# A change to a kernel

A Trainium2 kernel in Tile. Each change is traced through the code before it is run; then its result is given, and at the end why.

## The inputs

From the reference program:

~~~python
kernel_name = 'mk_conv_preact_d4_conv_nchw32_f53d75'
~~~

The reference program's inputs, by name, type and shape:

~~~text
x: float32 [8, 32, 256, 256]
L0_conv_w1: float32 [32, 32, 3, 3]
L0_conv_b1: float32 [32]
L0_conv_g1: float32 [32]
L0_conv_beta1: float32 [32]
L0_conv_w2: float32 [32, 32, 3, 3]
L0_conv_b2: float32 [32]
L0_conv_g2: float32 [32]
L0_conv_beta2: float32 [32]
L1_conv_t_grid: float32 [1, 256]
L1_conv_x_grid: float32 [1, 256]
L1_conv_wp1r: float32 [32, 32, 4]
L1_conv_wp1i: float32 [32, 32, 4]
L1_conv_wp2r: float32 [32, 32, 4]
L1_conv_wp2i: float32 [32, 32, 4]
L1_conv_wrr: float32 [32, 32, 4, 4]
L1_conv_wri: float32 [32, 32, 4, 4]
L2_conv_pn_g: float32 [32]
L2_conv_pn_b: float32 [32]
L2_conv_k1_ln_g: float32 [16]
L2_conv_k1_ln_b: float32 [16]
L2_conv_k1_ws: float32 [16, 128]
L2_conv_k1_wb: float32 [16, 16]
L2_conv_k1_bb: float32 [16]
L2_conv_k2_ln_g: float32 [16]
L2_conv_k2_ln_b: float32 [16]
L2_conv_k2_ws: float32 [16, 128]
L2_conv_k2_wb: float32 [16, 16]
L2_conv_k2_bb: float32 [16]
L2_conv_k3_ln_g: float32 [32]
L2_conv_k3_ln_b: float32 [32]
L2_conv_k3_ws: float32 [32, 256]
L2_conv_k3_wb: float32 [32, 32]
L2_conv_k3_bb: float32 [32]
L2_conv_k4_ln_g: float32 [32]
L2_conv_k4_ln_b: float32 [32]
L2_conv_k4_ws: float32 [32, 256]
L2_conv_k4_wb: float32 [32, 32]
L2_conv_k4_bb: float32 [32]
~~~

## The kernel

This version passes the check below. Parts that the changes do not touch are left out, as marked.

~~~python
import math
from contextlib import ExitStack
import numpy as np
import concourse.bass as bass
import concourse.tile as tile
from concourse import mybir
from concourse._compat import with_exitstack
F32 = mybir.dt.float32
AF = mybir.ActivationFunctionType
ALU = mybir.AluOpType
AX = mybir.AxisListType
PSUM = bass.MemoryType.PSUM
DRAM = bass.MemoryType.DRAM
P = 128
NB = 8
NC = 32
H = W = 256
RB = 64
NPIX = RB * W
FD = 512
M1 = M2 = 4
SUB = 128
NGRID = 8
GN_EPS = 1e-5
BN_EPS = 1e-5
LN_EPS = 1e-5
NORM_EPS = 1e-5
CLIP = float(np.float32(1.0 - 1e-5))
RADIUS = float(np.arctanh(np.float64(np.float32(1.0 - 1e-4))))
ROUND = 1.5 * 2.0**23
LOG_SET = "natural_log_exp_and_others"
class Ctx:
    def __init__(self, tc, ins, const, stat):
        self.tc = tc
        self.nc = tc.nc
        self.ins = ins
        self.const = const
        self.stat = stat
        self.kept = {}
    def keep(self, name, pool=None):
        if name not in self.kept:
            src = self.ins[name]
            t = (pool or self.const).tile(list(src.shape), F32, name=f"k_{name}", tag=f"k_{name}", bufs=1)
            self.nc.sync.dma_start(t[:], src)
            if pool is not None:
                return t
            self.kept[name] = t
        return self.kept[name]
    def fill(self, name, value):
        if name not in self.kept:
            t = self.const.tile([P, 1], F32, name=f"f_{name}", tag=f"f_{name}")
            self.nc.gpsimd.memset(t[:], value)
            self.kept[name] = t
        return self.kept[name]
# ... lines 55 to 62 stand in the diff
def combine_stats(cx, psum, mv, avg, eps, scale, bias):
    nc = cx.nc
    s = lambda tag: cx.stat.tile([P, 1], F32, name=tag, tag=f"cs_{tag}", bufs=2)
    pm = psum.tile([P, 2, FD], F32, name="pm", tag="q")
    nc.tensor.matmul(pm[:, 0, 0:1], avg[:], mv[:, 0:1], start=True, stop=True)
    d, q, m, v = s("d"), s("q"), s("m"), s("v")
    nc.vector.tensor_copy(m[:], pm[:, 0, 0:1])
    nc.vector.tensor_tensor(d[:], mv[:, 0:1], m[:], ALU.subtract)
    nc.vector.scalar_tensor_tensor(q[:], d[:], d[:], mv[:, 1:2], ALU.mult, ALU.add)
    nc.tensor.matmul(pm[:, 1, 0:1], avg[:], q[:], start=True, stop=True)
    nc.vector.tensor_copy(v[:], pm[:, 1, 0:1])
    rsqrt_col(cx, scale, v[:], eps, "c")
    nc.vector.scalar_tensor_tensor(bias, m[:], -1.0, scale, ALU.mult, ALU.mult)
def flat(ap):
    return ap.rearrange("p a b -> p (a b)")
def cut_factor(cx, work, psum, sq, n):
    nc = cx.nc
    ones = cx.keep("ones32")
    pq = psum.tile([P, 2, FD], F32, name="pq", tag="q")
    for t in range(n // FD):
        nc.tensor.matmul(pq[:, t, :], ones[:], sq[:, t * FD : (t + 1) * FD], start=True, stop=True)
    s = work.tile([P, 2 * FD], F32, name="cut", tag="cut")
    nc.vector.tensor_scalar(s[:, :n], flat(pq)[:, :n], 1.0 / RADIUS**2, 1.0, ALU.mult, ALU.max)
    nc.scalar.activation(s[:, :n], s[:, :n], AF.Ln)
    nc.scalar.activation(s[:, :n], s[:, :n], AF.Exp, scale=-0.5)
    return s
def conv_and_cut(cx, work, psum, pad, wconv, bias, out_dram, bn):
    nc = cx.nc
    HP = P // 2
    for g in range(16):
        acc = psum.tile([P, 2, FD], F32, name="acc", tag="acc")
        for tap in range(9):
            dy, dx = divmod(tap, 3)
            for i in range(2):
                rows = slice(i * HP, (i + 1) * HP)
                for t in range(2):
                    r = 4 * g + 2 * t + dy
                    nc.tensor.matmul(
                        acc[t * HP : (t + 1) * HP, i, :],
                        wconv[rows, tap, rows],
                        pad[rows, r : r + 2, dx : dx + W],
# ... lines 104 to 106 left out
        sq = work.tile([P, 2 * FD], F32, name="sq", tag="sq", bufs=4)
# ... lines 108 to 125 left out
def artanh_over(cx, work, psum, squares):
    nc = cx.nc
    gather = cx.keep("gather")
    q = psum.tile([P, 2, FD], F32, name="pn", tag="q")
    for t, sq in enumerate(squares):
# ... lines 131 to 134 left out
    ln, w, f, p, z = (nt(x) for x in ("ln", "w", "f", "p", "z"))
# ... lines 136 to 154 left out
def first_pass(cx, x, v1):
    nc = cx.nc
    bn = cx.stat.tile([P, NB * 32, 6], F32, name="bn", tag="bn")
    vec = cx.keep("vec0")
    spread, halo, g8 = cx.keep("spread"), cx.keep("halo"), cx.keep("avg_gn")
    nc.scalar.preload_act_table_set(LOG_SET)
    with (
        cx.tc.tile_pool(name="padA", bufs=2) as padp,
        cx.tc.tile_pool(name="workA", bufs=2) as work,
        cx.tc.tile_pool(name="psA", bufs=2, space=PSUM) as psum,
    ):
        wconv = cx.keep("cw1", padp)
        for b in range(NB):
# ... lines 168 to 177 left out
            gs = cx.stat.tile([P, 32, 6], F32, name="gs", tag="gs", bufs=2)
            for t in range(32):
                nc.vector.bn_stats(gs[:, t, :], pad[:, 1 + 2 * t : 3 + 2 * t, 1 : W + 1])
            mv = cx.stat.tile([P, 2], F32, name="mv", tag="mv", bufs=2)
# ... lines 182 to 184 left out
            sc, nb = sb[:, 0:1], sb[:, 1:2]
            edge = pad[:, 0 : RB + 2 : RB + 1, 1 : W + 1]
            sq = work.tile([P, 2 * FD], F32, name="sq", tag="sq", bufs=4)
# ... lines 188 to 199 left out
            for g in range(4):
                squares = []
                for i in range(4):
                    r = 1 + 16 * g + 4 * i
                    rows = pad[:, r : r + 4, 1 : W + 1]
                    sq = work.tile([P, 2 * FD], F32, name="sq", tag="sq", bufs=4)
# ... lines 206 to 211 left out
                for i in range(4):
                    r = 1 + 16 * g + 4 * i
                    rows = pad[:, r : r + 4, 1 : W + 1]
# ... lines 215 to 226 left out
def batch_norm(cx, bn, gamma, beta, tag):
    nc = cx.nc
    mv = cx.stat.tile([P, 2], F32, name="bmv", tag=f"bmv{tag}")
    nc.vector.bn_aggr(mv[:], bn[:])
    sb = cx.stat.tile([P, 2], F32, name="bsb", tag=f"bsb{tag}")
    with cx.tc.tile_pool(name=f"psBN{tag}", bufs=1, space=PSUM) as psum:
# ... lines 233 to 236 left out
def second_pass(cx, v1, sb, v2):
    nc = cx.nc
    bn = cx.stat.tile([P, NB * 32, 6], F32, name="bn", tag="bn")
    vec, halo = cx.keep("vec0"), cx.keep("halo")
    sc, tb = sb[:, 0:1], sb[:, 1:2]
    with (
        cx.tc.tile_pool(name="padB", bufs=2) as padp,
        cx.tc.tile_pool(name="workB", bufs=2) as work,
        cx.tc.tile_pool(name="psB", bufs=2, space=PSUM) as psum,
# ... lines 246 to 259 left out
                sq = work.tile([P, 2 * FD], F32, name="sq", tag="sq", bufs=4)
# ... lines 261 to 277 left out
def third_pass(cx, v2, sb, x, x1):
    nc = cx.nc
    norms = cx.stat.tile([P, NB, 2], F32, name="norm1", tag="norm1")
    gather, spread = cx.keep("gather"), cx.keep("spread")
    sc, tb = sb[:, 0:1], sb[:, 1:2]
    NT = 8
    CH = NT * FD
    with (
        cx.tc.tile_pool(name="workC", bufs=2) as work,
        cx.tc.tile_pool(name="psC", bufs=2, space=PSUM) as psum,
# ... lines 288 to 291 left out
                sq = work.tile([P, 2 * FD], F32, name="sq", tag="sq", bufs=4)
# ... lines 293 to 311 left out
            gs = cx.stat.tile([P, 32, 6], F32, name="gs", tag="gs", bufs=2)
# ... lines 313 to 315 left out
                xt = work.tile([P, CH], F32, name="xt", tag="xt")
# ... lines 317 to 338 left out
            mv = cx.stat.tile([P, 2], F32, name="mv", tag="mv", bufs=2)
# ... lines 340 to 345 left out
    class View:
        def tile(self, shape, dtype, name, tag):
            return pool.tile(shape, dtype, name=name, tag="f")
    return View()
def spread_norms(cx, norms):
# ... lines 351 to 353 left out
    with (
        cx.tc.tile_pool(name="spw", bufs=2) as work,
        cx.tc.tile_pool(name="spp", bufs=2, space=PSUM) as psum,
# ... lines 357 to 365 left out
def laplace_forward(cx, x1, norms, scratch):
    nc = cx.nc
    KP = NC * M1
    with (
        cx.tc.tile_pool(name="g", bufs=1) as gp,
        cx.tc.tile_pool(name="wl", bufs=2) as work,
    ):
# ... lines 373 to 377 left out
        with cx.tc.tile_pool(name="pg", bufs=2, space=PSUM) as psum:
            for axis, grid in ((0, "L1_conv_x_grid"), (1, "L1_conv_t_grid")):
# ... lines 380 to 385 left out
                BL = 2 * FD
# ... lines 387 to 424 left out
        acc = gp.tile([NB * M1, 2, NC, 2, M2], F32, name="racc", tag="racc")
        nc.vector.memset(acc[:], 0.0)
        with (
            cx.tc.tile_pool(name="pz", bufs=1, space=PSUM) as psz,
            cx.tc.tile_pool(name="pt", bufs=2, space=PSUM) as pst,
        ):
            for i in range(NC):
                xs = work.tile([P, NB, W], F32, name="xs", tag="xs")
# ... lines 433 to 452 left out
                half = NB // 2
# ... lines 454 to 479 left out
def laplace_inverse(cx, x1, scratch, x2):
    nc = cx.nc
    KP = NC * M1
    BL = 4
    with (
        cx.tc.tile_pool(name="c1", bufs=1) as cp,
        cx.tc.tile_pool(name="e", bufs=2) as ep,
        cx.tc.tile_pool(name="wi", bufs=2) as work,
        cx.tc.tile_pool(name="pu", bufs=3, space=PSUM) as psu,
        cx.tc.tile_pool(name="po", bufs=3, space=PSUM) as pso,
    ):
# ... lines 491 to 509 left out
        for axis, grid in ((0, "L1_conv_x_grid"), (1, "L1_conv_t_grid")):
            nc.sync.dma_start(zgrid[:, axis, :], cx.ins[grid].to_broadcast([P, W]))
        st = cp.tile([P, NB, NC, 6], F32, name="st2", tag="st2")
        for blk in range(NC // BL):
            for axis in range(2):
                t = lambda tag: ep.tile([P, BL, W], F32, name=tag, tag=f"e_{tag}")
                mag, turn, k, cs, sn = (t(n) for n in ("mag", "turn", "k", "cs", "sn"))
# ... lines 517 to 545 left out
            for j in range(BL):
                i = blk * BL + j
                xt = work.tile([P, NB, 2 * W], F32, name="xt", tag="xt")
                nc.sync.dma_start(xt[:], x1[:, i].rearrange("b (y t) w -> y b (t w)", t=2))
                for b in range(NB):
                    pu = psu.tile([P, 2, W], F32, name="pu", tag="pu")
# ... lines 552 to 570 left out
                    nc.vector.bn_stats(st[:, b, i, :], xt[:, b, :])
                nc.sync.dma_start(x2[:, i].rearrange("b (y t) w -> y b (t w)", t=2), xt[:])
        return row_norms(cx, cp, psu, st)
def row_norms(cx, pool, psum, st):
    nc = cx.nc
    avg, pick = cx.keep("avg_all", pool), cx.keep("pick")
    n = NB * NC
    t = lambda tag: pool.tile([P, NB, NC], F32, name=tag, tag=f"rn_{tag}")
    mean, dif, var, pm = t("mean"), t("dif"), t("var"), t("pm")
    f2 = lambda x: x.rearrange("p b c -> p (b c)")
    s6 = st.rearrange("p b c s -> p (b c) s")
    col = lambda k: s6[:, :, k]
    nc.vector.tensor_tensor(f2(mean), col(1), col(4), ALU.add)
    nc.vector.tensor_scalar(f2(mean), f2(mean), 0.5, None, ALU.mult)
    nc.vector.tensor_tensor(f2(dif), col(1), col(4), ALU.subtract)
# ... lines 586 to 589 left out
    def average(src, out):
        p = psum.tile([P, 2, W], F32, name="pu", tag="pu")
        nc.tensor.matmul(p[:, 0, :n], avg[:], f2(src), start=True, stop=True)
        nc.vector.tensor_copy(f2(pm), p[:, 0, :n])
        pair = pm.rearrange("p b (g s) -> p (b g) s", s=2)
# ... lines 595 to 599 left out
    average(mean, m)
    nc.vector.tensor_tensor(f2(dif), f2(mean), f2(m), ALU.subtract)
    nc.vector.tensor_tensor(f2(dif), f2(dif), f2(dif), ALU.mult)
    nc.vector.tensor_tensor(f2(var), f2(var), f2(dif), ALU.add)
    average(var, v)
    rs, nb = t("rs"), t("nb")
    rsqrt_col(cx, f2(rs), f2(v), GN_EPS, "r")
    nc.vector.scalar_tensor_tensor(f2(nb), f2(m), -1.0, f2(rs), ALU.mult, ALU.mult)
    out = cx.stat.tile([P, NB, 2], F32, name="norm2", tag="norm2")
    for k, src in enumerate((rs, nb)):
# ... lines 610 to 812 stand in the diff
    n = R * W
    with cx.tc.tile_pool(name="wp", bufs=2) as work:
        for b in range(NB):
            rows = x3[b].rearrange("p (r w) -> p r w", w=W)
            dst = out[b].rearrange("c (rb r) w -> rb c (r w)", rb=4)
            for k in range(RB // R):
                raw = work.tile([P, R + 2, W], F32, name="raw", tag="raw")
                lo, hi = k * R - 1, k * R + R + 1
                if k == 0:
                    nc.gpsimd.memset(raw[0:32, 0, :], 0.0)
                    nc.sync.dma_start(raw[32:128, 0, :], rows[0:96, RB - 1, :])
                if hi > RB:
                    nc.gpsimd.memset(raw[96:128, R + 1, :], 0.0)
                    nc.sync.dma_start(raw[0:96, R + 1, :], rows[32:128, 0, :])
                a, z = max(lo, 0), min(hi, RB)
                nc.sync.dma_start(raw[:, a - lo : z - lo, :], rows[:, a:z, :])
# ... lines 829 to 831 left out
                nc.vector.tensor_scalar(
                    v[:, :, 1 : W + 1], raw[:], norms[:, b, 0:1], norms[:, b, 1:2], ALU.mult, ALU.add
# ... lines 834 to 838 left out
                acc = work.tile([P, R, W], F32, name="acc", tag="acc")
                first = True
                for dy, dx, near, far in ((1, 1, 128, 1), (1, 0, 64, 2), (1, -1, 32, 4), (0, 1, 16, 8)):
                    s = work.tile([P, R + 1, W + 2], F32, name="s", tag="s", bufs=3)
                    r0 = 0 if dy else 1
                    c0, c1 = (0, W + 1) if dx == 1 else (1, W + 1) if dx == 0 else (1, W + 2)
                    d = s[:, r0 : R + 1, c0:c1]
                    nc.gpsimd.tensor_tensor(
                        d, v[:, r0 + dy : R + 1 + dy, c0 + dx : c1 + dx], v[:, r0 : R + 1, c0:c1], ALU.subtract
                    )
                    nc.scalar.activation(d, d, AF.Sigmoid, scale=10.0)
                    here = s[:, 1 : R + 1, 1 : W + 1]
                    there = s[:, 1 - dy : R + 1 - dy, 1 - dx : W + 1 - dx]
                    t = acc if first else work.tile([P, R, W], F32, name="t", tag="t")
                    nc.vector.scalar_tensor_tensor(
                        t[:], here, float(near) / far, there, ALU.mult, ALU.subtract
                    )
                    if not first:
                        nc.vector.scalar_tensor_tensor(acc[:], t[:], float(far), acc[:], ALU.mult, ALU.add)
                    first = False
                fa = acc.rearrange("p r w -> p (r w)")
                nc.vector.tensor_scalar(fa, fa, 15.0, 1.0 / 255.0, ALU.add, ALU.mult)
                nc.vector.tensor_tensor(acc[:], acc[:], raw[:, 1 : R + 1, :], ALU.add)
                nc.sync.dma_start(dst[:, :, k * n : (k + 1) * n], fa)
@with_exitstack
def layers(ctx: ExitStack, tc: tile.TileContext, ins, out):
    const = ctx.enter_context(tc.tile_pool(name="const", bufs=1))
    stat = ctx.enter_context(tc.tile_pool(name="stat", bufs=1))
    dram = ctx.enter_context(tc.tile_pool(name="dram", bufs=1, space=DRAM))
    cx = Ctx(tc, ins, const, stat)
    image = lambda name, shape: [dram.tile(shape, F32, name=f"{name}{b}", tag=f"{name}{b}") for b in range(NB)]
    whole = lambda name: dram.tile([NB, NC, H, W], F32, name=name, tag=name)
    vec = cx.keep("vec0")
    v1, v2 = image("v1_", [P, NPIX]), image("v2_", [P, NPIX])
    bn = first_pass(cx, ins["x"], v1)
    sb = batch_norm(cx, bn, vec[:, 1:2], vec[:, 2:3], 1)
    bn = second_pass(cx, v1, sb, v2)
    sb = batch_norm(cx, bn, vec[:, 4:5], vec[:, 5:6], 2)
    x1 = whole("x1")
    norms = third_pass(cx, v2, sb, ins["x"], x1)
    tc.strict_bb_all_engine_barrier()
    scratch = dram.tile([2, NB * M1, NC * M2], F32, name="res1", tag="res1")
    x2 = whole("x2")
    laplace_forward(cx, x1, spread_norms(cx, norms), scratch)
    norms = laplace_inverse(cx, x1, scratch, x2)
# ... lines 884 to 890 stand in the diff
    p = np.arange(P)
    f = np.float32
# ... lines 893 to 902 stand in the diff
    out["quarter"] = np.full((P, P), 0.25, f)
    out["pick"] = (ch[:, None] == np.arange(32)[None, :]).astype(f)
    gather = np.zeros((P, 8, 32), f)
    for t in range(8):
        gather[p, t, 4 * t + p // 32] = 1.0
    out["gather"] = gather
    out["spread"] = np.ascontiguousarray(gather.transpose(2, 1, 0))
    halo = np.ones((P, 2), f)
    halo[:32, 0] = 0.0
    halo[96:, 1] = 0.0
    out["halo"] = halo
    turn = 2.0 * np.pi * np.outer(np.arange(SUB), np.arange(SUB)) / SUB
    out["dft_cos"] = np.cos(turn).astype(f)
    out["dft_sin"] = np.sin(turn).astype(f)
    out["dft_nsin"] = -out["dft_sin"]
    out["dft_freq"] = (2.0 * np.pi * np.fft.fftfreq(SUB)).astype(f)[:, None]
    out["mask_k"] = (p[:, None] // M1 == np.arange(NC)[None, :]).astype(f)
    return out
def _block_diagonal(blocks, where):
    out = np.zeros((P, blocks.shape[0], P), np.float32)
    for rows, cols in where:
        out[np.ix_(rows, range(blocks.shape[0]), cols)] = blocks.transpose(1, 0, 2)
    return out
def _laid_out(a):
    out = {"x": a["x"]}
    blocks = [np.arange(32) + 32 * rb for rb in range(4)]
    for k in (1, 2):
        taps = a[f"L0_conv_w{k}"].transpose(2, 3, 1, 0).reshape(9, NC, NC)
        out[f"cw{k}"] = _block_diagonal(taps, [(r, r) for r in blocks])
    names = [f"L0_conv_{n}{k}" for k in (1, 2) for n in ("b", "g", "beta")]
    out["vec0"] = np.tile(np.stack([a[n] for n in names], axis=1), (4, 1))
    for n in ("L1_conv_t_grid", "L1_conv_x_grid"):
        out[n] = a[n]
    poles = [f"L1_conv_wp{k}{c}" for k in (1, 2) for c in "ri"]
    for n in poles:
        out[n] = a[n]
    out["poles"] = np.stack([a[n].transpose(0, 2, 1).reshape(P, NC) for n in poles], axis=1)
    re, im = (a[f"L1_conv_wr{c}"].transpose(2, 0, 1, 3) for c in "ri")
    both = np.stack([np.stack([re, im], axis=3), np.stack([im, re], axis=3)], axis=2)
# ... lines 942 to 949 stand in the diff
    for k, (feat, block) in feature.items():
        ws, wb = a[f"L2_conv_k{k}_ws"], a[f"L2_conv_k{k}_wb"]
        o, i = wb.shape
        mats = np.concatenate([ws.reshape(o, i, NGRID).transpose(2, 1, 0), wb.T[None]], axis=0)
        where = []
        for blk in range(P // i):
            rows = np.flatnonzero(block == blk)
            where.append(rows[np.argsort(feat[rows])])
# ... lines 958 to 964 stand in the diff
    from concourse.bass_utils import run_bass_kernel_spmd
    arrays = {k: np.ascontiguousarray(v) for k, v in _laid_out({k: np.asarray(v) for k, v in inputs.items()}).items()}
    arrays.update(_constants())
    nc = bacc.Bacc("TRN2", target_bir_lowering=False, num_devices=1)
    ins = {k: nc.dram_tensor(f"in_{k}", v.shape, F32, kind="ExternalInput").ap() for k, v in arrays.items()}
    out = nc.dram_tensor("out_0", (NB, NC, H, W), F32, kind="ExternalOutput").ap()
    with tile.TileContext(nc) as tc:
        layers(tc, ins, out)
    r = run_bass_kernel_spmd(nc, [{f"in_{k}": v for k, v in arrays.items()}], core_ids=[0])
    return r.results[0]["out_0"]
~~~

## The check

Each version is built for the chip and then run in the instruction-level simulator with its race detector on. The run must end, and the outputs must be finite and agree with the reference within bounds. A version can fail by a data race, a semaphore race, a deadlock, NaN or inf, wrong values, a read of memory that it has not written, or a refusal by the build. The simulator fills memory that was never written with NaN and refuses most reads of bytes that still belong to an earlier tile. Tile gives a tile its slot at its first write; tiles of one tag take their slots in the order in which the code first writes them, while other ready work may be reordered; a deadlock over slots is found when the kernel is built. The race detector takes semaphore waits and drains, with what follows from them, as order. Queue order serves between TensorE's matmuls and transposes, except in the row-tile case below; on another engine it does not order a compute instruction's write after an earlier compute instruction's read, whatever the distance. It also counts as data races, when nothing orders them, two engines on one PSUM bank and 32-partition quadrant, reads included; two matmuls from different row tiles of one tiling mode into one bank and quadrant; and two Pool instructions in which different Q7 cores both read or both write the same 16 partitions, the cores being counted from each operand's start partition. A wait on an engine's compute instruction covers its earlier compute instructions. Most reads of SBUF or PSUM bytes last written under another tensor's name are refused, padding included.

## Change 1, to the kernel above

~~~diff
--- before.py
+++ after.py
@@ -55,8 +55,8 @@
 def rsqrt_col(cx, out, var, eps, tag):
     nc = cx.nc
     n = out.shape[-1]
-    ve = cx.stat.tile([P, n], F32, name="ve", tag=f"ve_{tag}", bufs=2)
-    half = cx.stat.tile([P, n], F32, name="half", tag=f"half_{tag}", bufs=2)
+    ve = cx.stat.tile([P, n], F32, name="ve", tag=f"ve_{tag}", bufs=1)
+    half = cx.stat.tile([P, n], F32, name="half", tag=f"half_{tag}", bufs=1)
     nc.vector.tensor_scalar(ve[:], var, eps, None, ALU.add)
     nc.gpsimd.memset(half[:], -0.5)
     nc.gpsimd.tensor_tensor(out, ve[:], half[:], ALU.pow)
@@ -610,203 +610,405 @@
         nc.vector.tensor_tensor(pm[:], src[:], pick[:].unsqueeze(1).to_broadcast([P, NB, NC]), ALU.mult)
         nc.vector.tensor_reduce(out[:, :, k], pm[:], AX.X, ALU.add)
     return out
-def layer_norm(cx, work, psum, src, center, mean):
-    nc = cx.nc
-    n = 2 * FD
-    pc = psum.tile([P, 2, FD], F32, name="pc", tag="q")
-    for t in range(2):
-        nc.tensor.matmul(pc[:, t, :], center[:], src[:, t * FD : (t + 1) * FD], start=True, stop=True)
-    sq = work.tile([P, n], F32, name="lsq", tag="lsq")
-    nc.scalar.activation(sq[:], flat(pc), AF.Square)
-    pv = psum.tile([P, 2, FD], F32, name="pv", tag="q")
-    for t in range(2):
-        nc.tensor.matmul(pv[:, t, :], mean[:], sq[:, t * FD : (t + 1) * FD], start=True, stop=True)
-    rs = work.tile([P, n], F32, name="lrs", tag="lrs")
-    nc.scalar.activation(rs[:], flat(pv), AF.Ln, bias=cx.fill("ln_eps", LN_EPS)[:])
-    nc.scalar.activation(rs[:], rs[:], AF.Exp, scale=-0.5)
-    out = work.tile([P, n], F32, name="lout", tag="lout")
-    nc.vector.tensor_tensor(out[:], flat(pc), rs[:], ALU.mult)
-    return out
+CHAINS = ((-3.5, 3), (-0.5, 3), (2.5, 2))
+BIG = 1e30
+UN = 4 * FD
+def interleave(a, b):
+    na, nb = len(a), len(b)
+    i = j = 0
+    while i < na or j < nb:
+        if j >= nb or (i < na and i * nb <= j * na):
+            a[i]()
+            i += 1
+        else:
+            b[j]()
+            j += 1
+def pipeline(jobs):
+    back = []
+    for job in jobs:
+        front, after = job()
+        interleave(back, front)
+        back = after
+    interleave(back, [])
 class Kan:
-    def __init__(self, cx, k, pool, center, mean):
+    def __init__(self, cx, k, pool, center, size, spread):
         nc = cx.nc
+        self.size, self.spread = size, spread
+        self.center = center
         self.w = cx.keep(f"kw{k}", pool)
         vec = cx.keep(f"kv{k}", pool)
         self.bias = vec[:, 2:3]
-        self.aff = pool.tile([P, 2], F32, name="aff", tag=f"aff{k}")
-        nc.vector.tensor_scalar(self.aff[:], vec[:, 0:2], 1.75, None, ALU.mult)
-        self.center, self.mean = center, mean
-def fast_kan(cx, work, psum, src, kan):
-    nc = cx.nc
-    n = 2 * FD
-    acc = psum.tile([P, 2, FD], F32, name="acc", tag="acc")
-    def add(k, rhs):
-        for t in range(2):
-            nc.tensor.matmul(
-                acc[:, t, :],
-                kan.w[:, k, :],
-                rhs[:, t * FD : (t + 1) * FD],
-                start=k == NGRID,
-                stop=k == NGRID - 1,
-            )
-    ln = layer_norm(cx, work, psum, src, kan.center, kan.mean)
-    sg = work.tile([P, n], F32, name="sg", tag="sg")
-    nc.vector.tensor_scalar(sg[:], src[:], -40.0, None, ALU.max)
-    nc.scalar.activation(sg[:], sg[:], AF.Exp, scale=-1.0)
-    nc.scalar.activation(sg[:], sg[:], AF.Ln, bias=1.0)
-    nc.scalar.activation(sg[:], sg[:], AF.Exp, scale=-1.0)
-    nc.gpsimd.tensor_tensor(sg[:], sg[:], src[:], ALU.mult)
-    add(NGRID, sg)
-    nc.vector.tensor_scalar(ln[:], ln[:], kan.aff[:, 0:1], kan.aff[:, 1:2], ALU.mult, ALU.add)
-    u2 = work.tile([P, n], F32, name="u2", tag="u2")
-    nc.gpsimd.tensor_tensor(u2[:], ln[:], ln[:], ALU.mult)
-    for j in range(NGRID):
-        c = j - 3.5
-        bs = work.tile([P, n], F32, name="bs", tag="bs", bufs=4)
-        nc.vector.scalar_tensor_tensor(bs[:], ln[:], 2.0 * c, u2[:], ALU.mult, ALU.subtract)
-        nc.scalar.activation(bs[:], bs[:], AF.Exp, bias=cx.fill(f"c2_{abs(c)}", -c * c)[:])
-        add(j, bs)
-    return acc
-def mixing(cx, x2, norms, x3, ydr, adr, ddr):
+        self.off = pool.tile([P, len(CHAINS) + 1], F32, name="off", tag=f"off{k}")
+        for d, (c, _) in enumerate(CHAINS):
+            nc.vector.tensor_scalar(self.off[:, d : d + 1], vec[:, 1:2], 1.75, -c, ALU.mult, ALU.add)
+        nc.vector.tensor_scalar(self.off[:, -1:], vec[:, 1:2], 3.5, None, ALU.mult)
+        self.centerg = pool.tile([P, P], F32, name="cg", tag=f"cg{k}")
+        nc.sync.dma_start(self.centerg[:], cx.ins[f"kg{k}"].to_broadcast([P, P]))
+        nc.vector.scalar_tensor_tensor(self.centerg[:], self.centerg[:], 1.75, center[:], ALU.mult, ALU.mult)
+        for c, m in CHAINS:
+            for e in range(1, m):
+                j = int(c + 3.5) + e
+                nc.vector.tensor_scalar(
+                    self.w[:, j, :], self.w[:, j, :], math.exp(-2 * e * c - e * e), None, ALU.mult
+                )
+class Mixer:
+    def __init__(self, cx, work, psum, cp):
+        self.cx, self.work, self.psum = cx, work, psum
+        self.gather = {n: cx.keep(f"gather{n}", cp) for n in (16, 32)}
+        self.spread = {n: cx.keep(f"spread{n}", cp) for n in (16, 32, "c")}
+        self.eps = cx.fill("ln_eps", LN_EPS)
+    def rstd(self, steps, src, center, size, spread, bias, then):
+        nc, work, psum = self.cx.nc, self.work, self.psum
+        gather, spread = self.gather[size], self.spread[spread]
+        sq = work.tile([P, UN], F32, name="lsq", tag="lsq", bufs=1)
+        rs = work.tile([P, P], F32, name="lrs", tag="lrs", bufs=2)
+        def centre(q):
+            cols = slice(q * FD, (q + 1) * FD)
+            pc = psum.tile([P, FD], F32, name="pc", tag="q", bufs=2)
+            nc.tensor.matmul(pc[:], center, src[:, cols], start=True, stop=True)
+            nc.scalar.activation(sq[:, cols], pc[:], AF.Square, bias=bias)
+        def narrow():
+            pn = psum.tile([P, FD], F32, name="pn", tag="q", bufs=2)
+            for m in range(4):
+                for j in range(4):
+                    nc.tensor.matmul(
+                        pn[32 * j : 32 * j + 32, :P],
+                        gather[:, m, :],
+                        sq[:, j * FD + m * P : j * FD + (m + 1) * P],
+                        start=m == 0,
+                        stop=m == 3,
+                    )
+            nc.scalar.activation(rs[:], pn[:, :P], AF.Ln, bias=self.eps[:])
+            nc.scalar.activation(rs[:], rs[:], AF.Exp, scale=-0.5)
+        def widen(q):
+            rows = slice(32 * q, 32 * q + 32)
+            pr = psum.tile([P, FD], F32, name="pr", tag="q", bufs=2)
+            for m in range(4):
+                nc.tensor.matmul(
+                    pr[:, m * P : (m + 1) * P], spread[rows, m, :], rs[rows, :], start=True, stop=True
+                )
+            then(q, pr)
+        for q in range(4):
+            steps.append(lambda q=q: centre(q))
+        steps.append(narrow)
+        for q in range(4):
+            steps.append(lambda q=q: widen(q))
+    def front(self, kan, get):
+        nc, work, psum = self.cx.nc, self.work, self.psum
+        steps = []
+        src = get
+        xs = work.tile([P, UN], F32, name="xs", tag="lsq", bufs=1)
+        es = [work.tile([P, UN], F32, name="e", tag="e", bufs=5) for _ in range(len(CHAINS) + 1)]
+        def scaled(q, pr):
+            cols = slice(q * FD, (q + 1) * FD)
+            nc.vector.tensor_tensor(xs[:, cols], src[:, cols], pr[:], ALU.mult)
+        self.rstd(steps, src, kan.center[:], kan.size, kan.spread, 0.0, scaled)
+        pu = {}
+        def recentre(h):
+            pu[h] = psum.tile([P, 2, FD], F32, name="pu", tag="u", bufs=1)
+            for t in range(2):
+                q = 2 * h + t
+                nc.tensor.matmul(
+                    pu[h][:, t, :], kan.centerg[:], xs[:, q * FD : (q + 1) * FD], start=True, stop=True
+                )
+        def square(h, d):
+            out = es[d][:, h * 2 * FD : (h + 1) * 2 * FD]
+            if d < len(CHAINS):
+                nc.scalar.activation(out, flat(pu[h]), AF.Square, bias=kan.off[:, d : d + 1])
+            else:
+                nc.scalar.activation(out, flat(pu[h]), AF.Exp, bias=kan.off[:, d : d + 1], scale=2.0)
+        for h in range(2):
+            steps.append(lambda h=h: recentre(h))
+            for d in range(len(CHAINS) + 1):
+                steps.append(lambda h=h, d=d: square(h, d))
+        return steps, es
+    def back(self, kan, es, silu, extra=(), whole=None):
+        nc, work, psum = self.cx.nc, self.work, self.psum
+        steps = []
+        acc = []
+        count = [0]
+        total = NGRID + 1 + len(extra)
+        def add(w, rhs, full=False):
+            if not acc:
+                acc.extend(psum.tile([P, FD], F32, name="acc", tag="acc", bufs=4) for _ in range(4))
+            for a in range(4):
+                for c in range(4):
+                    i, j = (a, c) if full else (c, a)
+                    out = slice(32 * i, 32 * i + 32)
+                    rows = slice(None) if full else out
+                    nc.tensor.matmul(
+                        acc[i][32 * j : 32 * j + 32, :],
+                        w[rows, out],
+                        rhs[rows, j * FD : (j + 1) * FD] if rhs.shape[-1] == UN else rhs[rows, :],
+                        start=count[0] == 0,
+                        stop=count[0] == total - 1,
+                    )
+            count[0] += 1
+        def first(d):
+            nc.scalar.activation(es[d][:], es[d][:], AF.Exp, scale=-1.0)
+        last = {}
+        def follow(d, e):
+            n = work.tile([P, UN], F32, name="en", tag="en", bufs=3)
+            prev = es[d] if e == 1 else last[d]
+            nc.vector.scalar_tensor_tensor(n[:], es[-1][:], BIG, prev[:], ALU.min, ALU.mult)
+            last[d] = n
+            add(kan.w[:, int(CHAINS[d][0] + 3.5) + e, :], n[:])
+        def basis(d):
+            first(d)
+            add(kan.w[:, int(CHAINS[d][0] + 3.5), :], es[d][:])
+        steps.append(lambda: basis(0))
+        if whole is None:
+            steps.append(lambda: add(kan.w[:, NGRID, :], silu[:]))
+        else:
+            steps.append(lambda: add(whole[:], silu[:], True))
+        steps.append(lambda: basis(1))
+        steps.append(lambda: follow(0, 1))
+        steps.append(lambda: basis(2))
+        steps.append(lambda: follow(0, 2))
+        for w, rhs in extra:
+            steps.append(lambda w=w, rhs=rhs: add(w, rhs))
+        steps.append(lambda: follow(2, 1))
+        steps.append(lambda: follow(1, 1))
+        steps.append(lambda: follow(1, 2))
+        return steps, acc
+    def silu(self, steps, src, out):
+        nc = self.cx.nc
+        steps.append(lambda: nc.vector.tensor_scalar(out[:], src[:], -40.0, None, ALU.max))
+        steps.append(lambda: nc.scalar.activation(out[:], out[:], AF.Exp, scale=-1.0))
+        steps.append(lambda: nc.scalar.activation(out[:], out[:], AF.Ln, bias=1.0))
+        steps.append(lambda: nc.scalar.activation(out[:], out[:], AF.Exp, scale=-1.0))
+        steps.append(lambda: nc.vector.tensor_tensor(out[:], out[:], src[:], ALU.mult))
+def mixing(cx, x2, norms, x3, ydr, sdr, adr, ddr):
     nc = cx.nc
     out_norms = cx.stat.tile([P, NB, 2], F32, name="norm3", tag="norm3")
-    n = 2 * FD
-    LD = 2 * n
     nc.scalar.preload_act_table_set(LOG_SET)
     with (
         cx.tc.tile_pool(name="cm", bufs=1) as cp,
         cx.tc.tile_pool(name="io", bufs=2) as io,
         cx.tc.tile_pool(name="wm", bufs=2) as work,
-        cx.tc.tile_pool(name="pm", bufs=2, space=PSUM) as psum,
+        cx.tc.tile_pool(name="pm", bufs=1, space=PSUM) as psum,
     ):
-        center = {k: cx.keep(f"center_{k}", cp) for k in ("a", "b", "c")}
-        mean = {k: cx.keep(f"mean_{k}", cp) for k in ("a", "b", "c")}
+        center = {n: cx.keep(f"center_{n}", cp) for n in (16, 32, "c")}
         kans = {
-            k: Kan(cx, k, cp, center[lay], mean[lay])
-            for k, lay in ((1, "b"), (2, "c"), (3, "a"), (4, "a"))
+            k: Kan(cx, k, cp, center[c], n, c)
+            for k, n, c in ((1, 16, 16), (2, 16, "c"), (3, 32, 32), (4, 32, 32))
         }
+        silu_c = cx.keep("kws2", cp)
         ident = cx.keep("ident", cp)
-        pn = cx.keep("pn", cp)
-        one_more = cp.tile([P, NB, 2], F32, name="res2", tag="res2")
-        nc.vector.tensor_scalar(one_more[:, :, 0], norms[:, :, 0], 1.0, None, ALU.add)
-        nc.vector.tensor_scalar(one_more[:, :, 1], norms[:, :, 1], kans[4].bias, None, ALU.add)
+        ones = cp.tile([P, 1], F32, name="ones", tag="ones")
+        nc.vector.memset(ones[:], 1.0)
+        pn_b = cx.keep("pn_b", cp)
+        pn_g = cp.tile([P, P], F32, name="png", tag="png")
+        nc.sync.dma_start(pn_g[:], cx.ins["pn_g"].to_broadcast([P, P]))
+        nc.vector.tensor_tensor(pn_g[:], pn_g[:], center[32][:], ALU.mult)
+        vecs = cp.tile([P, 4, NB], F32, name="vecs", tag="vecs")
+        nc.vector.tensor_scalar(vecs[:, 0, :], norms[:, :, 0], 1.0, None, ALU.add)
+        nc.vector.tensor_scalar(vecs[:, 1, :], norms[:, :, 1], kans[4].bias, None, ALU.add)
+        nc.vector.reciprocal(vecs[:, 2, :], norms[:, :, 0])
+        nc.vector.tensor_tensor(vecs[:, 2, :], vecs[:, 2, :], norms[:, :, 1], ALU.mult)
+        pb = psum.tile([P, FD], F32, name="pb", tag="q", bufs=2)
+        nb = cp.tile([P, NB], F32, name="nb", tag="nb")
+        nc.vector.tensor_copy(nb[:], norms[:, :, 1])
+        nc.tensor.matmul(pb[:, :NB], center[32][:], nb[:], start=True, stop=True)
+        nc.vector.tensor_copy(vecs[:, 3, :], pb[:, :NB])
+        mixer = Mixer(cx, work, psum, cp)
         def by_row(dr, rb, k):
             at = (rb * 8 + k) * W
             return dr[:, :, at : at + W].rearrange("h c w -> c h w")
-        def image_norm(b):
+        def load_rows(dr, k, tag, bufs):
+            t = io.tile([P, UN], F32, name=tag, tag=tag, bufs=bufs)
+            for rb in range(4):
+                nc.sync.dma_start(
+                    t[rb * 32 : rb * 32 + 32].rearrange("c (h w) -> c h w", w=W), by_row(dr, rb, k)
+                )
+            return t
+        scaled = {}
+        def image_norm(b, k):
+            if k == 0:
+                scaled[b] = tuple(work.tile([P, P], F32, name=n, tag=n) for n in ("cs", "cgs"))
+                for t, src in zip(scaled[b], (center[32], pn_g)):
+                    nc.vector.tensor_scalar(t[:], src[:], norms[:, b, 0:1], None, ALU.mult)
+            cs, cgs = scaled[b]
             xin = x2[b].rearrange("c (rb r) w -> rb c (r w)", rb=4)
-            for k in range(NPIX // LD):
-                xt = io.tile([P, LD], F32, name="xt", tag="xt")
-                nc.sync.dma_start(xt[:], xin[:, :, k * LD : (k + 1) * LD])
+            xt = io.tile([P, UN], F32, name="xt", tag="xt")
+            nc.sync.dma_start(xt[:], xin[:, :, k * UN : (k + 1) * UN])
+            xs = work.tile([P, UN], F32, name="xs", tag="lsq", bufs=1)
+            y = io.tile([P, UN], F32, name="yt", tag="yt")
+            sg = io.tile([P, UN], F32, name="st", tag="st")
+            front, back = [], []
+            def scale(q, pr):
+                cols = slice(q * FD, (q + 1) * FD)
+                nc.vector.scalar_tensor_tensor(
+                    xs[:, cols], xt[:, cols], vecs[:, 2, b : b + 1], pr[:], ALU.add, ALU.mult
+                )
+            def normed(h):
+                pu = psum.tile([P, 2, FD], F32, name="pu", tag="u", bufs=1)
+                for t in range(2):
+                    q = 2 * h + t
+                    nc.tensor.matmul(pu[:, t, :], cgs[:], xs[:, q * FD : (q + 1) * FD], start=True, stop=True)
                 nc.vector.tensor_scalar(
-                    xt[:], xt[:], norms[:, b, 0:1], norms[:, b, 1:2], ALU.mult, ALU.add
-                )
-                for h in range(2):
-                    part = xt[:, h * n : (h + 1) * n]
-                    y = layer_norm(cx, work, psum, part, center["a"], mean["a"])
-                    nc.vector.tensor_scalar(part, y[:], pn[:, 0:1], pn[:, 1:2], ALU.mult, ALU.add)
+                    y[:, h * 2 * FD : (h + 1) * 2 * FD], flat(pu), pn_b[:, 0:1], None, ALU.add
+                )
+            def store(dr, t):
                 for rb in range(4):
                     nc.sync.dma_start(
-                        by_row(ydr[b], rb, k),
-                        xt[rb * 32 : rb * 32 + 32].rearrange("c (h w) -> c h w", w=W),
-                    )
-        def down_columns(b):
-            for hf in range(2):
-                for k in range(32 * W // LD):
-                    at = (slice(None), slice(hf * 16, hf * 16 + 16), slice(k * LD, (k + 1) * LD))
-                    yt = io.tile([P, LD], F32, name="yt", tag="yt")
-                    nc.sync.dma_start(yt[:], ydr[b][at])
-                    at_out = io.tile([P, LD], F32, name="ot", tag="ot")
-                    for h in range(2):
-                        acc = fast_kan(cx, work, psum, yt[:, h * n : (h + 1) * n], kans[1])
+                        by_row(dr, rb, k), t[rb * 32 : rb * 32 + 32].rearrange("c (h w) -> c h w", w=W)
+                    )
+            mixer.rstd(front, xt, cs[:], 32, 32, vecs[:, 3, b : b + 1], scale)
+            front += [lambda: normed(0), lambda: normed(1)]
+            back.append(lambda: store(ydr[b], y))
+            mixer.silu(back, y, sg)
+            back.append(lambda: store(sdr[b], sg))
+            return front, back
+        def down_columns(b, hf, k):
+            at = lambda dr: dr[b][:, hf * 16 : hf * 16 + 16, k * UN : (k + 1) * UN].rearrange("h c q -> c h q")
+            y = io.tile([P, UN], F32, name="yt", tag="yt")
+            sg = io.tile([P, UN], F32, name="st", tag="st")
+            nc.sync.dma_start(y[:], at(ydr))
+            nc.sync.dma_start(sg[:], at(sdr))
+            front, es = mixer.front(kans[1], y)
+            back, acc = mixer.back(kans[1], es, sg)
+            out = io.tile([P, UN], F32, name="at", tag="at")
+            def finish():
+                for i in range(4):
+                    nc.vector.tensor_scalar(
+                        out[:, i * FD : (i + 1) * FD], acc[i][:], kans[1].bias, None, ALU.add
+                    )
+                for j in range(4):
+                    c0 = hf * 16
+                    dst = adr[b][:, c0 : c0 + 16, k * UN + j * FD : k * UN + (j + 1) * FD]
+                    dst = dst.rearrange("h (i c) q -> i c h q", c=4)
+                    for i in range(4):
+                        nc.sync.dma_start(dst[i], out[32 * j : 32 * j + 32, i * FD : (i + 1) * FD])
+            back.append(finish)
+            return front, back
+        def along_rows(b, k):
+            n = UN // 2
+            tiles = []
+            for dr, tag in ((ydr, "yt"), (sdr, "st")):
+                t = io.tile([P, 2, n], F32, name=tag, tag=tag)
+                src = dr[b].rearrange("h (c s) q -> s c h q", s=2)
+                for s in range(2):
+                    nc.sync.dma_start(t[:, s, :], src[s][:, :, k * n : (k + 1) * n])
+                tiles.append(t)
+            turned = [
+                io.tile([P, UN], F32, name="yc", tag="dt", bufs=1),
+                work.tile([P, UN], F32, name="sc", tag="sg", bufs=1),
+            ]
+            front, back = [], []
+            def turn(t, out, q, copy):
+                px = psum.tile([P, FD], F32, name="px", tag="q", bufs=2)
+                for blk in range(4):
+                    lo = (4 * q + blk) * 64
+                    for s in range(2):
+                        nc.tensor.matmul(
+                            px[64 * s : 64 * s + 64, blk * P : (blk + 1) * P],
+                            t[:, s, lo : lo + 64],
+                            ident[:],
+                            start=True,
+                            stop=True,
+                        )
+                copy(out[:, q * FD : (q + 1) * FD], px[:])
+            for q in range(4):
+                front.append(lambda q=q: turn(tiles[0], turned[0], q, nc.vector.tensor_copy))
+            more, es = mixer.front(kans[2], turned[0])
+            front += more
+            for q in range(4):
+                front.append(lambda q=q: turn(tiles[1], turned[1], q, nc.scalar.copy))
+            back, acc = mixer.back(kans[2], es, turned[1], whole=silu_c)
+            dc = work.tile([P, UN], F32, name="dc", tag="en", bufs=3)
+            ot = io.tile([P, 2, n], F32, name="at", tag="at")
+            def bias():
+                for i in range(4):
+                    nc.vector.tensor_scalar(
+                        dc[:, i * FD : (i + 1) * FD], acc[i][:], kans[2].bias, None, ALU.add
+                    )
+            def turn_back(blk):
+                pd = psum.tile([P, 4, 4, 32], F32, name="pd", tag="q", bufs=2)
+                for i in range(4):
+                    lo = i * FD + blk * P
+                    nc.tensor.transpose(pd[:, :, i, :], dc[:, lo : lo + P], ident[:])
+                src = pd.rearrange("p j i (w s c) -> p s j (i w) c", s=2, c=8)
+                dst = ot.rearrange("p s (j k w c) -> p s k j w c", j=4, k=4, c=8)
+                for s in range(2):
+                    nc.vector.tensor_copy(dst[:, s, blk], src[:, s])
+            def store():
+                dst = ddr[b].rearrange("h (c s) q -> s c h q", s=2)
+                for s in range(2):
+                    nc.sync.dma_start(dst[s][:, :, k * n : (k + 1) * n], ot[:, s, :])
+            back.append(bias)
+            for blk in range(4):
+                back.append(lambda blk=blk: turn_back(blk))
+            back.append(store)
+            return front, back
+        def together(b, k, held):
+            cols = slice(k * UN, (k + 1) * UN)
+            def third():
+                y, sg = load_rows(ydr[b], k, "yt", 2), load_rows(sdr[b], k, "st", 2)
+                at, dt = load_rows(adr[b], k, "at", 2), load_rows(ddr[b], k, "dt", 1)
+                front, es = mixer.front(kans[3], y)
+                back, acc = mixer.back(kans[3], es, sg, [(ident[:], at[:]), (ident[:], dt[:])])
+                def finish():
+                    for i in range(4):
                         nc.vector.tensor_scalar(
-                            at_out[:, h * n : (h + 1) * n], flat(acc), kans[1].bias, None, ALU.add
+                            at[:, i * FD : (i + 1) * FD], acc[i][:], kans[3].bias, None, ALU.add
                         )
-                    nc.sync.dma_start(adr[b][at], at_out[:])
-        def along_rows(b):
-            ysrc = ydr[b].rearrange("h (c s) q -> s c h q", s=2)
-            dout = ddr[b].rearrange("h (c s) q -> s c h q", s=2)
-            for k in range(32 * W // n):
-                yt = io.tile([P, 2, n], F32, name="yt", tag="yt")
-                ot = io.tile([P, 2, n], F32, name="ot", tag="ot")
-                for s in range(2):
-                    nc.sync.dma_start(yt[:, s, :], ysrc[s][:, :, k * n : (k + 1) * n])
-                for h in range(2):
-                    yb = work.tile([P, 8, 2, 64], F32, name="yb", tag="yb")
-                    for s in range(2):
-                        nc.gpsimd.tensor_copy(
-                            yb[:, :, s, :],
-                            yt[:, s, h * FD : (h + 1) * FD].rearrange("p (k w) -> p k w", w=64),
+                back.append(finish)
+                held["z"] = at
+                return front, back
+            def fourth():
+                z = held["z"]
+                if k == 0:
+                    diag[b] = work.tile([P, P], F32, name="diag", tag="diag")
+                    nc.vector.tensor_scalar(diag[b][:], ident[:], vecs[:, 1, b : b + 1], None, ALU.mult)
+                    gs[b] = cx.stat.tile([P, 32, 6], F32, name="gs", tag="gs", bufs=2)
+                xt = io.tile([P, UN], F32, name="xt", tag="xt")
+                nc.sync.dma_start(xt[:], x2[b].rearrange("c (rb r) w -> rb c (r w)", rb=4)[:, :, cols])
+                sg = work.tile([P, UN], F32, name="sg", tag="sg", bufs=1)
+                steps = []
+                mixer.silu(steps, z, sg)
+                front, es = mixer.front(kans[4], z)
+                back, acc = mixer.back(kans[4], es, sg, [(diag[b], ones[:].to_broadcast([P, FD]))])
+                front = front[:4] + steps[:1] + front[4:9] + steps[1:] + front[9:]
+                def finish():
+                    for i in range(4):
+                        c = slice(i * FD, (i + 1) * FD)
+                        nc.vector.scalar_tensor_tensor(
+                            xt[:, c], xt[:, c], vecs[:, 0, b : b + 1], acc[i][:], ALU.mult, ALU.add
                         )
-                    px = psum.tile([P, 2, FD], F32, name="px", tag="q")
-                    for blk in range(8):
-                        nc.tensor.transpose(
-                            flat(px)[:, blk * P : (blk + 1) * P],
-                            yb[:, blk].rearrange("p s w -> p (s w)"),
-                            ident[:],
+                        nc.vector.bn_stats(gs[b][:, 4 * k + i, :], xt[:, c])
+                    nc.sync.dma_start(x3[b][:, cols], xt[:])
+                    if k == NPIX // UN - 1:
+                        mv = cx.stat.tile([P, 2], F32, name="mv", tag="mv", bufs=2)
+                        nc.vector.bn_aggr(mv[:], gs[b][:])
+                        combine_stats(
+                            cx, View(psum), mv, cx.keep("avg_gn"), GN_EPS, out_norms[:, b, 0:1], out_norms[:, b, 1:2]
                         )
-                    xc = work.tile([P, n], F32, name="xc", tag="xc")
-                    nc.vector.tensor_copy(xc[:], flat(px))
-                    acc = fast_kan(cx, work, psum, xc, kans[2])
-                    dc = work.tile([P, n], F32, name="dc", tag="dc")
-                    nc.vector.tensor_scalar(dc[:], flat(acc), kans[2].bias, None, ALU.add)
-                    pd = psum.tile([P, 2, FD], F32, name="pd", tag="q")
-                    for blk in range(8):
-                        nc.tensor.transpose(
-                            flat(pd)[:, blk * P : (blk + 1) * P], dc[:, blk * P : (blk + 1) * P], ident[:]
-                        )
-                    blocks = flat(pd).rearrange("p (k s w) -> p s k w", s=2, w=64)
-                    for s in range(2):
-                        nc.vector.tensor_copy(
-                            ot[:, s, h * FD : (h + 1) * FD].rearrange("p (k w) -> p k w", w=64),
-                            blocks[:, s],
-                        )
-                for s in range(2):
-                    nc.sync.dma_start(dout[s][:, :, k * n : (k + 1) * n], ot[:, s, :])
-        def together(b):
-            xin = x2[b].rearrange("c (rb r) w -> rb c (r w)", rb=4)
-            gs = cx.stat.tile([P, 32, 6], F32, name="gs", tag="gs", bufs=2)
-            for k in range(NPIX // LD):
-                cols = slice(k * LD, (k + 1) * LD)
-                xt = io.tile([P, LD], F32, name="xt", tag="xt")
-                nc.sync.dma_start(xt[:], xin[:, :, cols])
-                tiles = []
-                for dr, tag in ((ydr, "yt"), (adr, "at"), (ddr, "dt")):
-                    t = io.tile([P, LD], F32, name=tag, tag=tag)
-                    for rb in range(4):
-                        nc.sync.dma_start(
-                            t[rb * 32 : rb * 32 + 32].rearrange("c (h w) -> c h w", w=W),
-                            by_row(dr[b], rb, k),
-                        )
-                    tiles.append(t)
-                yt, at, dt = tiles
-                nc.gpsimd.tensor_tensor(at[:], at[:], dt[:], ALU.add)
-                nc.vector.tensor_scalar(
-                    xt[:], xt[:], one_more[:, b, 0:1], one_more[:, b, 1:2], ALU.mult, ALU.add
-                )
-                for h in range(2):
-                    half = slice(h * n, (h + 1) * n)
-                    acc = fast_kan(cx, work, psum, yt[:, half], kans[3])
-                    z = at[:, half]
-                    nc.vector.scalar_tensor_tensor(z, flat(acc), kans[3].bias, z, ALU.add, ALU.add)
-                    acc = fast_kan(cx, work, psum, z, kans[4])
-                    nc.vector.tensor_tensor(xt[:, half], flat(acc), xt[:, half], ALU.add)
-                for t in range(LD // FD):
-                    nc.vector.bn_stats(gs[:, k * (LD // FD) + t, :], xt[:, t * FD : (t + 1) * FD])
-                nc.sync.dma_start(x3[b][:, cols], xt[:])
-            mv = cx.stat.tile([P, 2], F32, name="mv", tag="mv", bufs=2)
-            nc.vector.bn_aggr(mv[:], gs[:])
-            combine_stats(
-                cx, psum, mv, cx.keep("avg_gn"), GN_EPS, out_norms[:, b, 0:1], out_norms[:, b, 1:2]
-            )
-        image_norm(0)
+                back.append(finish)
+                return front, back
+            return third, fourth
+        gs, diag = {}, {}
+        norm = lambda b: [lambda k=k: image_norm(b, k) for k in range(NPIX // UN)] if b < NB else []
+        def maps12(b):
+            jobs = [lambda hf=hf, k=k: down_columns(b, hf, k) for hf in range(2) for k in range(4)]
+            return jobs + [lambda k=k: along_rows(b, k) for k in range(8)]
+        def maps34(b):
+            pairs = [together(b, k, {}) for k in range(NPIX // UN)]
+            jobs = [pairs[0][0]]
+            for k in range(1, len(pairs)):
+                jobs += [pairs[k][0], pairs[k - 1][1]]
+            return jobs + [pairs[-1][1]]
+        jobs = norm(0) + norm(1)
         for b in range(NB):
-            if b + 1 < NB:
-                image_norm(b + 1)
-            down_columns(b)
-            along_rows(b)
-            together(b)
+            jobs += maps12(b) + norm(b + 2) + maps34(b)
+        with cx.tc.manual_schedule():
+            pipeline(jobs)
     return out_norms
+class View:
+    def __init__(self, pool):
+        self.pool = pool
+    def tile(self, shape, dtype, name, tag):
+        return self.pool.tile(shape, dtype, name=name, tag="u", bufs=1)
 def binary_pattern(cx, x3, norms, out):
     nc = cx.nc
     R = 8
@@ -884,7 +1086,7 @@
     tc.strict_bb_all_engine_barrier()
     x3 = image("x3_", [P, NPIX])
     rows = [8, NC, 32 * W]
-    norms = mixing(cx, x2, norms, x3, image("y_", rows), image("a_", rows), image("d_", rows))
+    norms = mixing(cx, x2, norms, x3, *(image(n, rows) for n in ("y_", "s_", "a_", "d_")))
     tc.strict_bb_all_engine_barrier()
     binary_pattern(cx, x3, norms, out)
 def _constants():
@@ -893,10 +1095,16 @@
     same = lambda key: (key[:, None] == key[None, :]).astype(f)
     ch = p % 32
     out = {"ident": np.eye(P, dtype=f), "ones32": same(p // 32)}
-    for name, key, size in (("a", p // 32, 32), ("b", p % 16 // 2, 16), ("c", p % 64 // 8, 16)):
-        mean = same(key) / f(size)
-        out[f"mean_{name}"] = mean
-        out[f"center_{name}"] = np.eye(P, dtype=f) - mean
+    for size in (16, 32):
+        out[f"center_{size}"] = np.eye(P, dtype=f) - same(p // size) / f(size)
+        to = np.zeros((P, 4, 32), f)
+        for m in range(4):
+            to[p, m, 8 * m + p // size] = 1.0
+        out[f"gather{size}"] = to / f(size)
+        out[f"spread{size}"] = np.tile(to.transpose(2, 1, 0), (4, 1, 1))
+    turned = p // 8 % 8 * 16 + p // 64 * 8 + p % 8
+    out["center_c"] = out["center_16"][turned]
+    out["spreadc"] = np.ascontiguousarray(out["spread16"][:, :, turned])
     out["avg_gn"] = same(ch // 2) / f(8)
     out["avg_bn"] = same(ch) / f(4)
     out["avg_all"] = np.full((P, P), 1.0 / P, f)
@@ -942,8 +1150,8 @@
     out["res"] = np.tile(both.reshape(M1, NC, 2, NC * 2 * M2), (NB, 1, 1, 1))
     p = np.arange(P)
     feature = {
-        1: (p // 16 * 2 + p % 2, p % 16 // 2),
-        2: (p % 8 * 2 + p // 64, p % 64 // 8),
+        1: (p % 8 * 2 + p // 8 % 2, p // 16),
+        2: (p % 8 * 2 + p // 8 % 2, p // 16),
         3: (p % 32, p // 32),
         4: (p % 32, p // 32),
     }
@@ -958,7 +1166,11 @@
         out[f"kw{k}"] = _block_diagonal(mats, [(r, r) for r in where])
         vec = np.stack([a[f"L2_conv_k{k}_{n}"] for n in ("ln_g", "ln_b", "bb")], axis=1)
         out[f"kv{k}"] = vec[feat]
-    out["pn"] = np.tile(np.stack([a["L2_conv_pn_g"], a["L2_conv_pn_b"]], axis=1), (4, 1))
+        if k == 2:
+            out["kws2"] = out["kw2"][p // 8 % 8 * 16 + p // 64 * 8 + p % 8, NGRID]
+        out[f"kg{k}"] = np.ascontiguousarray(vec[feat, 0][None])
+    out["pn_g"] = np.tile(a["L2_conv_pn_g"], 4)[None]
+    out["pn_b"] = np.tile(a["L2_conv_pn_b"], 4)[:, None]
     return out
 def kernel(**inputs):
     import concourse.bacc as bacc
~~~

### Trace

1. The hunks in diff order.
 - `rsqrt_col`: tags `ve_*` and `half_*` go from two slots to one.
 - `layer_norm`, `fast_kan` and the old `mixing` go. `interleave`, `pipeline`, `Kan`, `Mixer`, a new `mixing` under `manual_schedule()` and `View` come. PSUM tags are `q` (2), `u` (1) and `acc` (4). SBUF tags with 8192-byte slots are `lsq`, `e`, `en`, `sg`, `xt`, `yt`, `st`, `at`, `dt`.
 - `layers`: a fourth DRAM image, `s_`.
 - `_constants`: `center_16/32/c`, `gather16/32`, `spread16/32/c`.
 - `_laid_out`: feature maps of maps 1 and 2, `kws2`, `kg{k}`, `pn_g`, `pn_b`.

2. `rsqrt_col`. A second call writes `ve` on Vector only after the Pool `pow` has read the first. Each call fills both tiles before reading them and none spans calls, so one slot serves.

3. PSUM. `q` tiles are [P, 512] fp32, one bank, times 2. `u` is [P, 2, 512], two banks. `acc` is 4 × one bank. `pd` is [P,4,4,32] = 512 floats. The total is 2 + 2 + 4 = 8 banks, exactly full. `View` puts `combine_stats`' `pm` into `u`, so no ninth bank appears.

4. SBUF bytes per partition.
 - `io` is 4 tags × 2 × 8192 + 8192 = 73728.
 - `work` is (1+5+3+1) × 8192 + 1024 + 3072 = 86016.
 - `cp` is 18432 (kw) + 2048 (cg) + 1536 (centers) + 1024 + 1536 + 512 (ident) + 512 (kws2) + 512 (png) and about 500 of small tiles, near 26600.
 - These sum to about 186350 against about 208 KiB, leaving about 26600.
 - `stat`, on the printed lines: `bn` 6144, `gs` 1536, `ve_r` and `half_r` 2048, small ones under 1000. `const`: `spread` 4096, `gather` 1024, a few 512-byte matrices. That is near 19000. It fits on the printed lines.

5. Row tiles in `add`. In the ordinary form `i, j = c, a`, bank `acc[i]`, partitions 32j, operands at rows 32i. Every row-tiled matmul into bank i therefore uses row tile i. The `full` form uses all 128 rows, another tiling mode. `widen(q)` puts four matmuls of row tile q into one bank; the next use of that slot waits for Vector's read. In `add`, `start` is set once per bank and quadrant, and in `narrow` the four quadrants j each get `start` at m == 0, which clears only the quadrant written. No PSUM conflict is found.

6. Layout. `acc[i]` at partitions 32j holds row group i, column chunk j.
 - Map 3 writes that into `at`, so z is block-transposed; map 4 transposes again, giving row block j', chunk i', matching `xt[:, c]`.
 - Map 1 loads `h c q -> c h q`, so p = 8c + h, and feature `p % 8 * 2 + p // 8 % 2` is 2h + c%2 with block c//2, as in the old map. The store's `(i c)` with c=4 inverts it.
 - Map 2: input p = 64s + w, `turned[p]` = 16(w//8) + 8s + w%8. `center_c` and `kws2` permute rows and `spreadc` columns by it. In `turn_back`, o = 16w + 8s + c and position = 256j + 64·blk + 8(2i+w) + c; both rearranges say this.

7. Arithmetic. exp(-(u-c-e)²) = exp(-(u-c)²)·exp(2u)^e·exp(-2ec-e²). The last factor is folded into `w`; indices 0-2, 3-5, 6-7 cover all eight. `off` gives 1.75b - c, and 3.5b for exp(2u). `min` with `BIG` guards the growing factor. `image_norm` uses (x + nb/s)·r through a center scaled by s, which is the same value. Map 4's bias row enters by `diag` times ones.

8. Is any DRAM row loaded before its store is traced? Backs run one job late. For b = 6 and 7 `norm(b + 2)` is empty, so `together(b, 0)` loads `ddr` before along_rows(7) stores. That load takes rows rb·8 + 0 = 0, 8, 16, 24; along_rows(7) stores q from 7·1024, rows 28 to 31. Row 24 belongs to k=6, whose back finished beside job 7's front. The first load of row 28 is k=4, far later. `ydr`, `sdr` and `adr` have many jobs between store and load. This closes.

9. Slots of `e` under the traced order. Five slots, four held by the previous job. Down after down: nb=19, na=10. New e0 at step 10 takes the fifth, e1 at 11 follows `follow(0,1)` (i=3, j=6), e2 at 12 follows `follow(2,1)` (i=6, j=12). e3 at 13 needs old e1, whose last reader `follow(1,1)` (i=7) is traced at j=14, after it. Is this a cycle? The e3 write is on Scalar. `follow(1,1)`'s read is on Vector, needs an `en` slot freed by `follow(0,1)`'s matmuls and `follow(0,2)`, and old e1 from an earlier Scalar exp. It needs nothing of the blocked write, so with engines advancing separately Scalar merely waits.

10. Tighter case: together's third map before another third, na=12. `follow(1,1)` is i=9, j=15, after `recentre(1)` at 14, which waits for `pu[0]`, whose reader square(0,3) is waiting for e3's slot. Vector's `follow(1,1)` multiply needs only matmuls queued before `recentre(1)`; its own matmuls come later and do not hold old e1. Scalar, then TensorE, are released. No cycle.

11. Slot `u` at the image's end. The fourth map's back (na=11) runs `finish` at j=18, before square(1,3) of the next down job. `pm` must wait for that read. Scalar's square(1,3) needs only matmuls already queued, and `combine_stats` has no Scalar instruction, so TensorE's wait ends.

12. Slot `dt`, one buffer: job T1's load is issued before T0's `(ident, dt)` matmuls are traced. The sync queue waits there; T0's own loads were issued earlier, so its back proceeds. T2's load follows T1's back. `at` with two slots: T2 loads after F0's front has read T0's. `sg`: F7 rewrites it at step 4, F6's silu matmul is at j=3. `lsq`: `xs` is first written after `narrow` has read `sq`. Steps 9 to 12 share one reliance: the manual order must hold per engine and not as one global order. The printed lines do not say which.

13. New operands. Broadcast DMA sources `kg`, `pn_g` are (1, 128). `pd[:, :, i, :]` as a transpose output has 128 elements, stepped, fp32, within one bank. Pool work is only in `rsqrt_col`, on SBUF. The vector ops read at most one PSUM tensor. All constants are named as `keep` asks, `spreadc` included.

14. Weighing. Values, banks, space and DRAM order close. The riskiest new access is the e3 write of step 9, closed by `follow(1,1)` on Vector, which waits on nothing behind it. What remains is a slot deadlock if the build orders globally. The forecast is a pass, with deadlock as the main alternative.

Verdict before the run: it passes the check (chance of passing: 72 in 100).

### Result

The version passed the check. It also gave the right result on a Trainium2 chip.

## Why change 1 passed

A near version deadlocked:

~~~text
DeadlockException: Deadlock detected!
Tile dc_31323 (needed by I-31886, InstTensorScalarPtr from kernel.py::921) is waiting for a slot of tag 'lsq' of pool 'wm' (bufs=1); all of that tag's slots are held by xs_31631.
If the tiles on a line above must be live at the same time, raise bufs= for their tag or give some of them another tag.
  line 1181, in kernel: with tile.TileContext(nc) as tc:
~~~

From that version to this one (the hunks that bear on the fault; 3 others are left out):

~~~diff
--- before.py
+++ after.py
@@ -915,5 +917,5 @@
                 front.append(lambda q=q: turn(tiles[1], turned[1], q, nc.scalar.copy))
             back, acc = mixer.back(kans[2], es, turned[1], whole=silu_c)
-            dc = work.tile([P, UN], F32, name="dc", tag="lsq", bufs=1)
+            dc = work.tile([P, UN], F32, name="dc", tag="en", bufs=3)
             ot = io.tile([P, 2, n], F32, name="at", tag="at")
             def bias():
~~~

The risky tile is `dc`, which `bias` first writes in the back of `along_rows`, interleaved with the next job's front. That front holds `xs` in the single `lsq` slot from its first `widen` until `recentre(1)`.

Between two `along_rows` jobs the back has 15 steps and the front 27. `bias` is back step 9 and is traced before front step 17. `xs` is written from steps 9 to 12 and last read at step 18.

With `tag="lsq", bufs=1`, `dc` waits for `xs`, and `xs` waits for `recentre(1)`. `turn_back(0)` is traced before step 18, so its TensorE transposes, which need `dc`, stand ahead of `recentre(1)`: a cycle. The message names tag `lsq`, held by `xs_31631`. Which two jobs it met is not printed; this pair is likely.

The line that keeps it right is `tag="en", bufs=3`. The other `en` tiles come from `follow` in the same back, and every reader of theirs is traced before `bias`. No front tile uses that tag.

The deciding rule comes from the message and the trace order: a slot must not be needed ahead, on a queue, of the read that frees it. The three hunks left out are not printed; they are given as not bearing on the fault, the step counts above are those of the passing version, and no hunk was run alone.

The trace in hindsight. The forecast was right. Steps 9 to 11 decided it with sound slot traces, but no step examined `dc`, and step 12 checked `lsq` only for `sq` and `xs`.

Step 4, "1024 + 1536": each of the three new spreads is 4 × 128 × 4 = 2048 bytes, so 6144. `cp` is about 31000 and the remainder about 22200, not "about 26600"; it still fits.

Step 13, "Pool work is only in `rsqrt_col`": `cx.fill("ln_eps", LN_EPS)` also runs `self.nc.gpsimd.memset`.

Step 12 left open whether the manual order holds per engine. The pass settles it for these traces, since a global order would block e3 of step 9. Step 4's `stat` and `const` total was an estimate, partly over left-out lines.

To carry over. When a hand-ordered pipeline interleaves one job's back with the next job's front, take each single-slot tag used by both and trace whether the back's tile is first written, and read by a queue, before the front's last read on that queue.
